# A change to a kernel

A Trainium2 kernel in raw Bass. Each change is traced through the code before it is run; then its result is given, and at the end why.

## The inputs

From the reference program:

~~~python
kernel_name = 'mk_prb_d2_jaxref_r8_4bf721'
~~~

The reference program's inputs, by name, type and shape:

~~~text
L0_attn_x: float32 [2, 1024, 512]
L0_attn_Wqkv: float32 [512, 384]
L0_attn_bqkv: float32 [384]
L0_attn_Wo: float32 [128, 512]
L0_attn_bo: float32 [512]
L0_ffn_W_res: float32 [16, 512]
L0_ffn_W_pre: float32 [4, 512]
L0_ffn_W_post: float32 [4, 512]
L0_ffn_H_res_base: float32 [4, 4]
L0_ffn_H_pre_base: float32 [4]
L0_ffn_H_post_base: float32 [4]
L0_ffn_gate: float32 [1]
L0_ffn_W_branch: float32 [128, 128]
L1_attn_Wq: float32 [4096, 512]
L1_attn_Wk_down: float32 [256, 512]
L1_attn_Wv_down: float32 [256, 512]
L1_attn_Wk_up: float32 [1024, 256]
L1_attn_Wv_up: float32 [1024, 256]
L1_attn_Wo: float32 [512, 4096]
L1_ffn_weight: float32 [512, 512]
L1_ffn_lora_A: float32 [8, 512, 16]
L1_ffn_lora_B: float32 [8, 16, 512]
L1_ffn_gw1: float32 [32, 512]
L1_ffn_gb1: float32 [32]
L1_ffn_ln_gamma: float32 [32]
L1_ffn_ln_beta: float32 [32]
L1_ffn_gw2: float32 [8, 32]
L1_ffn_gb2: float32 [8]
~~~

## The kernel

This version passes the check below. Parts that the changes do not touch are left out, as marked.

~~~python
from contextlib import ExitStack
import numpy as np
import concourse.bass as bass
from concourse import mybir
F32 = mybir.dt.float32
F32R = mybir.dt.float32r
BF16 = mybir.dt.bfloat16
ALU = mybir.AluOpType
ACT = mybir.ActivationFunctionType
AX = mybir.AxisListType
P = 128
B, S, HID = 2, 1024, 512
N = B * S
NT = N // P
TB = S // P
CH = HID // P
D = 128
LN_EPS = 1e-5
RMS_EPS = 1.1920929e-07
NS = 4
NZ = NS * NS
NLOG = NZ + 2 * NS
# ... lines 23 to 29 left out
LAT = D // 4
LATW = KV_HEADS * LAT
LC = LATW // P
KVW = KV_HEADS * D
EXP, TOPK, RANK = 8, 2, 16
GH = 4 * EXP
ALPHA = 1.0 / RANK
CAPACITY = int(3.0 * N / EXP)
# ... lines 38 to 40 left out
class Shared:
    def __init__(self, nc):
        self.nc, self.own, self.cleared = nc, [], []
    def semaphore(self, name):
        self.own.append(self.nc.alloc_semaphore(name))
# ... lines 46 to 53 left out
XT, WQ, WO, REST, SCALING, KEPT = 34, 66, 82, 98, 202, 204
def placed(nc, name, kb, shape, dt=F32):
    return nc.alloc_sbuf_tensor_at(name, shape, dt, offset=BASE + int(kb * 1024))
class Column:
    def __init__(self, nc, kb, end):
        self.nc, self.at, self.end = nc, kb, end
    def __call__(self, name, shape, dt=F32):
        kb = self.at
        bytes_ = (2 if dt == BF16 else 4) * int(np.prod(shape[1:]))
        self.at += -(-bytes_ // 32) * 32 / 1024
        assert self.at <= self.end, (name, self.at, self.end)
        return placed(self.nc, name, kb, shape, dt)
def mm3(pe, out, terms, start=True, stop=True):
    n = len(terms)
    for i, (wh, wl, xh, xl) in enumerate(terms):
        pe.matmul(out, wh, xh, start=start and i == 0, stop=False)
        pe.matmul(out, wh, xl, start=False, stop=False)
        last = pe.matmul(out, wl, xh, start=False, stop=stop and i == n - 1)
    return last
def f32(ap):
    return ap.bitcast(F32)
# ... lines 75 to 86 left out
def layer0_project(nc, a, m, bank):
    with ExitStack() as ctx:
        def sem(name):
            return m.semaphore(name)
# ... lines 91 to 97 left out
        sb = Column(nc, 196, SCALING)
# ... lines 99 to 108 left out
        xn, x1 = m.xn0, m.acc
# ... lines 110 to 112 left out
        st_done, mv_done, var_eps, rstd_ok, xn_ok = sem("a_st"), sem("a_mv"), sem("a_var"), sem("a_rstd"), sem("a_xn")
        square, rms_ok, bo_ok = sem("a_square"), sem("a_rms"), sem("a_bo")
        wl_hi, wl_lo, wq_hi, wq_lo = sem("a_wlhi"), sem("a_wllo"), sem("a_wqhi"), sem("a_wqlo")
        xT_mm, xT_hi, xT_lo = sem("a_xTmm"), sem("a_xThi"), sem("a_xTlo")
# ... lines 117 to 121 left out
        TQ = 4
# ... lines 123 to 144 left out
        def _(pool):
# ... lines 146 to 152 left out
            def rstd_of(n):
                cols = slice(TQ * n, TQ * n + TQ)
# ... lines 155 to 158 left out
            def rms_of(half):
                cols = slice(TB * half, TB * half + TB)
# ... lines 161 to 195 left out
        def _(dve):
            done = 0
            def after(ins):
                nonlocal done
                done += 1
                ins.then_inc(head_done, 1)
                dve.wait_ge(head_done, done)
# ... lines 203 to 213 left out
            def norm(t):
                if t % TQ == 0:
                    dve.wait_ge(rstd_ok, t // TQ + 1)
                    dve.wait_ge(mv_done, t + TQ)
                    if t == 3 * TQ:
                        dve.wait_ge(wq_lo, 1)
                dve.tensor_scalar(xn[:, t, :], x1[:, t, :], mv[:, t, 0:1], rstd[:, t:t + 1], ALU.subtract,
                                  ALU.mult).then_inc(xn_ok, 1)
            def low_xT(t):
                dve.wait_ge(xT_hi, t + 1)
                cols = slice(t * P, t * P + P)
                dve.tensor_tensor(xT0_l[:, :, cols], turn_bank(t)[:].rearrange("p (c t) -> p c t", c=CH),
                                  f32(xT0_h[:, :, cols]), ALU.subtract).then_inc(xT_lo, 1)
# ... lines 227 to 274 left out
        def _(act):
# ... lines 276 to 281 left out
            def high_xT(*tiles):
                for t in tiles:
                    act.wait_ge(xT_mm, t + 1)
                    act.activation(xT0_h[:, :, t * P:t * P + P], turn_bank(t)[:].rearrange("p (c t) -> p c t", c=CH),
                                   ACT.Copy).then_inc(xT_hi, 1)
# ... lines 287 to 343 left out
        def _(pe):
            pe.wait_ge(const, 5)
            def turn_x(*tiles):
                for t in tiles:
                    pe.wait_ge(xn_ok, t + 1)
                    if t >= 4:
                        pe.wait_ge(xT_lo, t - 3 if t < 10 else t - 1)
                    for c in range(CH):
                        last = pe.transpose(turn_bank(t)[:, c * P:(c + 1) * P], xn[:, t, c * P:(c + 1) * P], m.ident[:])
                    last.then_inc(xT_mm, 1)
            def product(bk, wh, wl, out, n):
                cols = slice(512 * n, 512 * n + 512)
# ... lines 356 to 371 left out
            def turn_v(n):
# ... lines 373 to 375 left out
                for k in range(TQ):
                    last = pe.transpose(bank[6][:, k * D:k * D + D], vT[:, k * P:k * P + P], m.ident[:])
                last.then_inc(v_mm, 1)
            def turn_lg(n):
# ... lines 380 to 382 left out
                for k in range(TQ):
                    last = pe.transpose(log_place(n)[:, k * NLOG:(k + 1) * NLOG], lgT[:, k * P:k * P + P], m.ident[0:NLOG, 0:NLOG])
# ... lines 385 to 419 left out
def layer0_mix(nc, a, m, bank, bank2):
    with ExitStack() as ctx:
        def sem(name):
            return m.semaphore(name)
        sb = Column(nc, 196, SCALING)
        UQ = 4
# ... lines 426 to 428 left out
        sm, row, col, lrow, lcol = m.sk_sum, m.sk_row, m.sk_col, m.sk_lrow, m.sk_lcol
# ... lines 430 to 439 left out
        xn, x1 = m.xn0, m.acc
# ... lines 441 to 448 left out
        part_ok, part_mm, added = sem("b_part"), sem("b_partmm"), sem("b_added")
        RW_MAX, RW_DONE, GATE, LATER_HEAD = 2, 5, 8, 13
        TURNS, WEIGHS = ((0, 1, 2), (3, 4), (5, 6), (7,)), ((0,), (1, 2), (3, 4), (5, 6, 7))
        FIRST_MAX, PER_UNIT = 3, 17
        BY_ACT, SHARE_SLOTS = range(TB - 3, TB), UQ
        CHUNKS = (SINKHORN_ITERS - SINKHORN_CHUNK - EARLY_HALVES // 2, SINKHORN_CHUNK)
        block = ctx.enter_context(nc.Block())
        @block.sync
        def _(sp):
# ... lines 458 to 469 left out
        def _(pool):
# ... lines 471 to 481 left out
        def _(dve):
            done = 0
            def after(ins):
                nonlocal done
                done += 1
                ins.then_inc(chain, 1)
                dve.wait_ge(chain, done)
# ... lines 489 to 526 left out
            for t in range(NT):
                at = FIRST_MAX + PER_UNIT * (t // UQ)
# ... lines 529 to 562 left out
            mixes, at = 0, 2 * sum(CHUNKS)
# ... lines 564 to 586 left out
        def _(act):
# ... lines 588 to 601 left out
            def take_y(n):
                act.wait_ge(y_mm, n + 1)
                act.activation(y[:, UQ * n:UQ * n + UQ, :].rearrange("p t d -> p (t d)"), bank[1][:], ACT.Copy).then_inc(y_ok, 1)
            def logs():
                act.wait_ge(factors, 1)
                act.activation(lrow[:], row[:], ACT.Ln).then_inc(logs_ok, 1)
                act.activation(lcol[:], col[:], ACT.Ln).then_inc(logs_ok, 1)
                act.wait_ge(z_ok, 1)
                act.activation(K[:], Z[:], ACT.Exp).then_inc(k_ok, 1)
            for unit in range(UNITS + 1):
                for qt in range(UQ):
                    if unit:
                        if qt == 0:
                            take_y(unit - 1)
                        for j in TURNS[qt]:
# ... lines 617 to 620 left out
                            act.activation(pT[:, n % PT_SLOTS, :], bank[n % 2][:], ACT.Copy).then_inc(t_ok, 1)
# ... lines 622 to 632 left out
                if unit:
                    act.wait_ge(pv_mm, TB * unit)
                    act.activation(oT[:], bank[6][:], ACT.Copy).then_inc(o_ok, 1)
# ... lines 636 to 641 left out
                if unit == 2:
                    act.wait_ge(m.ffn_in, 16 * 5)
                    for high, low in m.right[0][:-1]:
                        act.activation(high[:], f32(low[:]), ACT.Copy).then_inc(m.ffn_hi, 1)
# ... lines 646 to 656 left out
            act.activation(high[:], f32(low[:]), ACT.Copy).then_inc(m.ffn_hi, 1)
        @block.tensor
        def _(pe):
            def branch_in(n):
# ... lines 661 to 663 left out
                for k in range(UQ):
                    for j in range(NS):
                        last = pe.matmul(bank[0][:, k * P:(k + 1) * P], shares[:, k, j, :], m.ident[:], start=j == 0, stop=j == NS - 1)
                last.then_inc(xp_mm, 1)
            def branch(n):
                pe.wait_ge(xpT_ok, n + 1)
                for k in range(UQ):
                    last = pe.matmul(bank[1][:, k * P:(k + 1) * P], y[:, UQ * n + k, :], wbr[:], start=True, stop=True)
                last.then_inc(y_mm, 1)
            for unit in range(UNITS + 1):
                b, bp = unit * UQ // TB, (unit - 1) * UQ // TB
                for qt in range(UQ):
                    if unit < UNITS:
# ... lines 677 to 679 left out
                        for half in range(2):
                            ks = slice(b * S + 512 * half, b * S + 512 * half + 512)
                            last = pe.matmul(bank[2 + 2 * (t % 2) + half][:], m.q0[:, t * P:t * P + P], m.k0[:, ks], start=True, stop=True)
                        last.then_inc(s_mm, 1)
# ... lines 684 to 718 left out
            for n, t in enumerate(BY_ACT):
                for j in range(NS + 1):
                    e = (NS + 1) * n + j
                    pe.wait_ge(part_ok, NS * (e + 1))
                    if j == 0:
                        pe.matmul(bank[2 + n][:], m.ones[0:1, :], bo[:], start=True, stop=False)
                    pe.matmul(bank[2 + n][:], m.ident[:], shares[:, e % SHARE_SLOTS, :, :].rearrange("p i d -> p (i d)"), start=False,
                              stop=j == NS).then_inc(part_mm, 1)
def layer1_inputs(nc, a, m, bank, b):
    with ExitStack() as ctx:
        def sem(name):
            return m.semaphore(f"c{b}_{name}")
        def at(name, kb, shape, dt=F32):
            return placed(nc, f"{name}{b}", kb, shape, dt)
        first, final = b == 0, b == B - 1
        TQ, HALVES = 4, 2
        x1 = m.acc[:, TB * b:TB * b + TB, :]
        xT_h, xT_l = m.xT[b][:, 0], m.xT[b][:, 1]
        RIGHT = m.right[b]
        (gw1_h, gw1_l), (la_h, la_l), (lb_h, lb_l), (wf_h, wf_l), (dn_h, dn_l) = RIGHT
        up_h, up_l = at("up_h", 98, [P, 2, LC, KVW], F32R), at("up_l", 114, [P, 2, LC, KVW], F32R)
        cmp_h, cmp_l = at("cmp_h", 130, [P, 2 * LC, S], F32R), at("cmp_l", 146, [P, 2 * LC, S], F32R)
        SLOTS = 4
        xn, st_kv = at("xn1", 162, [P, TB, HID]), at("kv_out", 162, [P, SLOTS, 2, 512], F32R)
        tmpT = at("tmpT", 190, [P, S])
        tmpT_first = at("tmpT_first", 178, [P, S])
        dn_parts = tuple(x[:].rearrange("p c (g k e) -> p c g k e", g=KV_HEADS, k=2) for x in (dn_h, dn_l))
# ... lines 746 to 751 stand in the diff
        stat, mv = sb("st1", [P, TB, 6]), sb("mv1", [P, TB, 2])
        veps, rstd, mhalf = sb("veps1", [P, TB]), sb("rstd1", [P, TB]), sb("mhalf1", [P, TB])
        h, hs = sb("h", [P, TB, GH]), sb("hs", [P, TB, GH])
# ... lines 755 to 761 stand in the diff
            bo, bo_in, bo_ok = sb("bo1", [P, HID]), sem("bo_in"), sem("bo_ok")
        w_in, const, w_lo, w_hi = sem("w_in"), sem("const"), sem("w_lo"), sem("w_hi")
        p_in = [sem(f"p_in{i}") for i in range(6)]
        parts_out = sem("parts_out")
        st_done, mv_done, var_eps, rstd_ok, xn_ok = sem("st"), sem("mv"), sem("var"), sem("rstd"), sem("xn")
        xT_mm, xT_hi, xT_lo = sem("xTmm"), sem("xThi"), sem("xTlo")
        h_mm, hT_ok, ht_mm, h_ok, lr_mm, lr_ok = (sem(n) for n in ("hmm", "hT", "htmm", "h", "lrmm", "lr"))
        main_mm, main_ok = sem("main"), sem("mainok")
        chain, hvar, hrstd, diff, ediff, cnt_mm = (sem(n) for n in ("chain", "hvar", "hrstd", "diff", "ediff", "cnt"))
        dn_mm, dn_hi, dn_ok = sem("dnmm"), sem("dnhi"), sem("dnok")
# ... lines 772 to 785 stand in the diff
            sp.dma_start(small[:], a["small1"]).then_inc(w_in, 16)
            if first:
                sp.dma_start(bo[:], a["small0"][:, 3 + NLOG:SMALL0]).then_inc(bo_in, 16)
                for kv in range(2):
                    sp.dma_start(f32(up_l[:, kv, :, :]), m.up_s[:, kv, :, :]).then_inc(p_in[kv], 16)
                sp.wait_ge(w_lo, 8)
                for k, (high, low) in enumerate(RIGHT):
                    sp.dma_start(m.parts[k][:, 0], f32(high[:])).then_inc(parts_out, 16)
                    sp.dma_start(m.parts[k][:, 1], f32(low[:])).then_inc(parts_out, 16)
                sp.wait_ge(w_lo, 16)
                for k, up in enumerate((up_h, up_l)):
                    sp.dma_start(m.up_parts[:, k], f32(up[:])).then_inc(parts_out, 16)
            else:
                for k in (3, 0, 1, 4, 2):
                    for j, part in enumerate(RIGHT[k]):
                        sp.dma_start(f32(part[:]), m.parts[k][:, j]).then_inc(p_in[k], 16)
                for k, up in enumerate((up_h, up_l)):
                    sp.dma_start(f32(up[:]), m.up_parts[:, k]).then_inc(p_in[5], 16)
            for w, (kind, i, n) in enumerate(ups):
                sp.wait_ge(kv_lo, w + 1)
                if kind == "k":
                    sp.dma_start(m.k_s[b * KV_HEADS + n, :, :, i * 512:i * 512 + 512], f32(st_kv[:, w % SLOTS])).then_inc(stored[w % SLOTS], 16)
                else:
                    dst = m.v_s[b, :, :, i, 4 * n:4 * n + 4, :].rearrange("p k g d -> p k (g d)")
# ... lines 810 to 826 stand in the diff
                sp.wait_ge(parts_out, 16 * 12)
                sp.wait_ge(spilled, 16)
        @block.gpsimd
        def _(pool):
            pool.memset(mhalf[:], -0.5).then_inc(const, 1)
            for e in range(EXP):
                pool.memset(rev[:, :, e:e + 1], float(EXP - e)).then_inc(const, 1)
            pool.wait_ge(const, 1 + EXP)
            def split_low(high, low):
                pool.tensor_tensor(low, f32(low), f32(high), ALU.subtract).then_inc(w_lo, 1)
            for n in range(HALVES):
                if first:
                    pool.wait_ge(m.ffn_hi, 5)
                    for c in (2 * n, 2 * n + 1):
                        split_low(wf_h[:, c], wf_l[:, c])
                cols = slice(TQ * n, TQ * n + TQ)
                pool.wait_ge(mv_done, TQ * (n + 1))
                pool.tensor_scalar(veps[:, cols], mv[:, cols, 1], 1.0, LN_EPS, ALU.mult, ALU.add).then_inc(var_eps, 1)
                pool.wait_ge(var_eps, n + 1)
                pool.tensor_tensor(rstd[:, cols], veps[:, cols], mhalf[:, cols], ALU.pow).then_inc(rstd_ok, 1)
            if first:
                for high, low in ((gw1_h, gw1_l), (la_h, la_l), (dn_h, dn_l), (lb_h, lb_l)):
                    split_low(high[:], low[:])
                for kv in range(2):
                    pool.wait_ge(p_in[kv], 16)
                    for c in range(LC):
                        for k in range(2):
                            ks = slice(512 * k, 512 * k + 512)
                            pool.tensor_tensor(up_h[:, kv, c, ks], f32(up_l[:, kv, c, ks]), m.zero[:].to_broadcast([P, 512]), ALU.add).then_inc(w_hi, 1)
                            pool.wait_ge(w_hi, 4 * kv + 2 * c + k + 1)
                            pool.tensor_tensor(up_l[:, kv, c, ks], f32(up_l[:, kv, c, ks]), f32(up_h[:, kv, c, ks]), ALU.subtract).then_inc(w_lo, 1)
                pool.wait_ge(bo_in, 16)
                for t in range(TB, NT):
                    pool.tensor_tensor(m.acc[:, t, :], m.acc[:, t, :], bo[:], ALU.add).then_inc(bo_ok, 1)
# ... lines 861 to 865 left out
        def latent_parts(d, bk):
            pr, n = downs[d]
            for half in range(2):
                for odd in range(2):
                    rows = slice(odd * 64, odd * 64 + 64)
                    cols = slice((2 * pr + half) * P + n * 64, (2 * pr + half) * P + n * 64 + 64)
                    src = bk[half * 64:half * 64 + 64, :].rearrange("p (t r q) -> p r q t", r=4, q=2)[:, :, odd, :]
                    yield cmp_h[rows, :, cols], cmp_l[rows, :, cols], src
        @block.vector
        def _(dve):
            def stats(n):
                for t in range(TQ * n, TQ * n + TQ):
                    dve.bn_stats(stat[:, t, :], x1[:, t, :]).then_inc(st_done, 1)
# ... lines 879 to 881 left out
            def norm(t):
                dve.wait_ge(rstd_ok, t // TQ + 1)
                dve.wait_ge(mv_done, t // TQ * TQ + TQ)
                dve.tensor_scalar(xn[:, t, :], x1[:, t, :], mv[:, t, 0:1], rstd[:, t:t + 1], ALU.subtract,
                                  ALU.mult).then_inc(xn_ok, 1)
            def low_xT(t):
                dve.wait_ge(xT_hi, t + 1)
# ... lines 889 to 898 stand in the diff
            def low_latent(d):
                dve.wait_ge(dn_hi, d + 1)
                for high, low, src in latent_parts(d, bank[DOWN_BANKS[d % 3]]):
                    last = dve.tensor_tensor(low, src, f32(high), ALU.subtract)
                last.then_inc(dn_ok, 1)
# ... lines 904 to 910 stand in the diff
                steps += 1
                ins.then_inc(chain, 1)
                dve.wait_ge(chain, steps)
            wide = lambda x: x.unsqueeze(2).to_broadcast([P, TB, GH])
            along = lambda x: x.unsqueeze(1).to_broadcast([P, TB, GH])
            bc = lambda x: x.unsqueeze(2).to_broadcast([P, TB, EXP])
            def gating():
                dve.wait_ge(h_ok, HALVES)
# ... lines 919 to 921 left out
                after(dve.tensor_tensor(h[:], h[:], wide(hstat[:, 0, :]), ALU.subtract))
# ... lines 923 to 942 left out
                for k in range(TOPK):
# ... lines 944 to 949 left out
                    after(dve.tensor_tensor(pick[:, :, k, :], score[:], bc(best[:]), ALU.is_equal))
                    if k + 1 < TOPK:
                        after(dve.scalar_tensor_tensor(out=gates[:], in0=pick[:, :, k, :], scalar=-1e38, in1=gates[:],
                                                       op0=ALU.mult, op1=ALU.add))
                    yield
                dve.tensor_tensor(best[:], top[:, 1, :], top[:, 0, :], ALU.subtract).then_inc(diff, 1)
                after(dve.tensor_reduce(m.counts[:, b], pick.rearrange("p t k e -> p (k e) t"), AX.X, ALU.add))
                if final:
                    dve.tensor_tensor(m.counts[:, 0], m.counts[:, 0], m.counts[:, 1], ALU.add).then_inc(diff, 1)
# ... lines 959 to 961 left out
                after(dve.tensor_scalar(tg[:, 0, :], tg[:, 1, :], 1.0, None, ALU.add))
                after(dve.reciprocal(tg[:, 0, :], tg[:, 0, :]))
                yield
                after(dve.tensor_tensor(tg[:, 1, :], tg[:, 1, :], tg[:, 0, :], ALU.mult))
                for k in range(TOPK):
                    after(dve.tensor_tensor(pick[:, :, k, :], pick[:, :, k, :], bc(tg[:, k, :]), ALU.mult))
# ... lines 968 to 1027 stand in the diff
                act.wait_ge(xT_mm, t + 1)
                act.activation(xT_h[:, :, t * P:t * P + P], bank[t % 2][:].rearrange("p (c t) -> p c t", c=CH),
                               ACT.Copy).then_inc(xT_hi, 1)
            def hidden(n):
                act.wait_ge(h_mm, n + 1)
                if n:
                    act.wait_ge(ht_mm, n)
                act.activation(hT[:], bank[2][0:GH, :], ACT.Identity, bias=gb1).then_inc(hT_ok, 1)
                act.wait_ge(lr_mm, n + 1)
                act.activation(tmpT[:, 512 * n:512 * n + 512], bank[3][:], ACT.Copy).then_inc(lr_ok, 1)
            def high_latent(d):
                act.wait_ge(dn_mm, d + 1)
# ... lines 1040 to 1071 stand in the diff
                pe.wait_ge(xn_ok, t + 1)
                if t >= 2:
                    pe.wait_ge(xT_lo, t - 1)
# ... lines 1075 to 1089 stand in the diff
                if n:
                    pe.wait_ge(hT_ok, n)
                    pe.wait_ge(lr_ok, n)
                elif first:
                    pe.wait_ge(w_lo, 6)
                else:
                    pe.wait_ge(p_in[0], 32)
                    pe.wait_ge(p_in[1], 32)
                for bk, (high, low), done in ((2, (gw1_h, gw1_l), h_mm), (3, (la_h, la_l), lr_mm)):
                    mm3(pe, bank[bk][:], [(high[:, c, :], low[:, c, :], xT_h[:, c, cols], xT_l[:, c, cols])
                                          for c in range(CH)]).then_inc(done, 1)
            def turn_h(n):
                pe.wait_ge(hT_ok, n + 1)
                if n:
                    pe.wait_ge(h_ok, n)
                for k in range(TQ):
                    last = pe.transpose(bank[7][:, k * GH:(k + 1) * GH], hT[:, k * P:(k + 1) * P], m.ident[0:GH, 0:GH])
                last.then_inc(ht_mm, 1)
            def down(d):
# ... lines 1109 to 1115 stand in the diff
                w = lambda x, c: x[:, c, 2 * pr:2 * pr + 2, :, :].rearrange("p g k e -> p (g k e)")
                x = lambda x, c: x[:, c, n * 512:n * 512 + 512]
                mm3(pe, bank[DOWN_BANKS[d % 3]][:], [(w(dn_parts[0], c), w(dn_parts[1], c), x(xT_h, c), x(xT_l, c))
                                                     for c in range(CH)]).then_inc(dn_mm, 1)
            def up(w):
                kind, i, n = ups[w]
                if w == 0:
                    pe.wait_ge(dn_ok, len(downs))
                    pe.wait_ge(lr_ok, HALVES)
# ... lines 1125 to 1132 stand in the diff
                    ks, ts = slice(n * D, n * D + D), slice(i * 512, i * 512 + 512)
                    terms = [(up_h[:, 0, c, ks], up_l[:, 0, c, ks], cmp_h[:, c, ts], cmp_l[:, c, ts]) for c in range(LC)]
                else:
                    if first and i == 0:
# ... lines 1137 to 1185 stand in the diff
            return m.semaphore(f"{name}{b}")
        HALF = S // 2
        ITERS = KV_HEADS
        named = Column(nc, REST, KEPT)
        def sb(name, shape, dt=F32):
            return named(f"{name}{b}", shape, dt)
        xT = m.xT[b]
        wq, wo, wq_in, wq_ok, wo_in = m.wq[b], m.wo[b], m.wq_in[b], m.wq_ok[b], m.wo_in[b]
        keys = sb("keys", [P, 2, S], F32R)
        vals = sb("vals", [P, 2, TB, D], F32R)
        q = sb("q", [P, 2, REP, S], F32R)
        probs = [sb("probs_even", [P, REP, S]), sb("probs_odd", [P, REP, S - P])]
        causal = sb("causal", [P, S], BF16)
        PT_SLOTS = 3
        pT = sb("pT", [P, PT_SLOTS, 2, REP * P], F32R)
        oT = sb("oT", [P, 2, 2, REP * P], F32R)
        free = sb("free", [P, 4])
        nmax, rsum, rinv = (sb(n, [P, TB, REP]) for n in ("nmax", "rsum", "rinv"))
# ... lines 1204 to 1239 left out
        def q_bank(k, first=False):
# ... lines 1241 to 1251 left out
        def steps(last):
# ... lines 1253 to 1294 left out
            for u in range(1, TB):
                n = TB - u + 1
                turns = [("turn", u - 1, k) for k in range(n)]
                rest = []
                for k in range(n):
                    rest += turns[k + LAG:k + LAG + 1] + [("weigh", u - 1, k)]
                first, second = len(rest) // 3, len(rest) * 2 // 3
# ... lines 1302 to 1352 left out
        def _(sp):
# ... lines 1354 to 1403 left out
        def _(pool):
# ... lines 1405 to 1469 left out
        def _(dve):
            def query_low(k, n, first=False):
                h, cols = q_place(k)
# ... lines 1473 to 1497 left out
            def body(it, last):
                for kind, *arg in steps(last):
# ... lines 1500 to 1506 left out
                    if kind == "max":
                        h = arg[1]
                        off, n, _ = columns(u)
# ... lines 1510 to 1547 left out
        def _(act):
            def query_high(k, n, first=False):
                h, cols = q_place(k)
                act.wait_ge(q_mm, n)
                act.activation(q[:, 0, h, cols], q_bank(k, first), ACT.Copy, scale=SCALE).then_inc(q_hi, 1)
            def body(it, last):
                for kind, *arg in steps(last):
                    u = arg[0]
                    if kind == "probs":
                        h = arg[1]
                        off, n, _ = columns(u)
# ... lines 1559 to 1569 left out
                    elif kind == "heads":
                        act.wait_ge(pv_mm, it * TILES + (PV0 + first_tile(u + 1)))
                        act.activation(oT[:, u % 2, 0, :], bank[O_BANK], ACT.Copy).then_inc(o_hi, 1)
# ... lines 1573 to 1588 left out
        def _(pe):
            def queries(k, chunks, first=False):
                h, cols = q_place(k)
# ... lines 1592 to 1594 left out
            def body(it, last):
                for kind, *arg in steps(last):
                    u = arg[0]
                    if kind == "scores":
# ... lines 1599 to 1609 left out
                        slot = bank2[2 * (h % 2)]
# ... lines 1611 to 1639 left out
                    elif kind == "project":
# ... lines 1641 to 1646 left out
                        mm3(pe, w_bank(u), [(oT[:, u % 2, 0, h * P:(h + 1) * P], oT[:, u % 2, 1, h * P:(h + 1) * P],
                                             wo[:, 0, h, :], wo[:, 1, h, :]) for h in range(REP)]).then_inc(w_mm, 1)
                    elif kind == "query":
# ... lines 1650 to 1653 left out
                        elif u >= REP:
                            if u == REP:
                                pe.wait_ge(wq_ok, it * CH + 2 * CH)
                            pe.wait_ge(x_add, it * TB + (X0 + int(u) - 1))
                        if u < QS - 1:
                            queries(u, range(CH)).then_inc(q_mm, 1)
                        elif u == QS - 1:
                            queries(u, range(1))
                        else:
                            queries(int(u), range(1, CH)).then_inc(q_mm, 1)
            pe.wait_ge(wq_ok, CH)
            for k in range(REP):
                queries(REP + k, range(CH), True).then_inc(q_mm, 1)
# ... lines 1667 to 1669 left out
def program(nc, a, out):
    with ExitStack() as ctx:
        psum = ctx.enter_context(nc.psum_tensor("psum", [P, 8 * 512], F32))
        bank = [psum[:, 512 * i:512 * i + 512] for i in range(8)]
        bank2 = [psum[:, 512 * i:512 * i + 1024] for i in range(7)]
        m = Shared(nc)
        m.acc = placed(nc, "acc", 0, [P, NT, HID])
        consts = Column(nc, 32, XT)
        m.ident, m.ones, m.zero = consts("ident", [P, P]), consts("ones", [P, P]), consts("zero", [P, 1])
# ... lines 1679 to 1684 left out
        m.pick, m.counts = kept("pick", [P, B, TB, TOPK, EXP]), kept("counts", [P, B, TOPK * EXP])
        m.allowed = kept("allowed", [P, TOPK, EXP])
# ... lines 1687 to 1691 left out
        m.wq_s, m.wo_s = internal("wq_copy", (KV_HEADS, P, CH, REP * D)), internal("wo_copy", (KV_HEADS, P, REP, HID))
# ... lines 1693 to 1696 left out
        m.parts = [internal("gw1_parts", (P, 2, CH, P)), internal("la_parts", (P, 2, CH, P)), internal("lb_parts", (P, 2, HID)),
                   internal("wf_parts", (P, 2, CH, HID)), internal("dn_parts", (P, 2, CH, HID))]
        m.up_parts = internal("up_parts", (P, 2, 2, LC, KVW))
        m.k_s = internal("k_parts", (B * KV_HEADS, P, 2, S))
        m.v_s = internal("v_parts", (B, P, 2, TB, KV_HEADS, D))
# ... lines 1702 to 1704 left out
        m.w_hi, m.wq_in, m.wq_ok, m.wo_in = ([ctx.enter_context(nc.semaphore(f"{n}{b}")) for b in range(B)]
                                             for n in ("w_hi", "wq_in", "wq_ok", "wo_in"))
        m.xn0 = placed(nc, "xn0", 98, [P, NT, HID])
        m.q0, m.k0, m.v0 = placed(nc, "q0", 130, [P, N]), placed(nc, "k0", 138, [P, N]), placed(nc, "v0", 146, [P, NT, D])
        m.logits = placed(nc, "logits", 194, [P, NT, NLOG])
        m.xT, m.wq, m.wo, m.right = [], [], [], []
        for b in range(B):
            m.xT.append(placed(nc, f"xT{b}", XT, [P, 2, CH, S], F32R))
            m.wq.append(placed(nc, f"wq{b}", WQ, [P, 2, CH, REP * D], F32R))
            m.wo.append(placed(nc, f"wo{b}", WO, [P, 2, REP, HID], F32R))
            places = ((178, "gw1", [P, CH, P]), (182, "la", [P, CH, P]), (186, "lb", [P, HID]), (WO, "wf", [P, CH, HID]),
# ... lines 1716 to 1724 stand in the diff
        m.end_stage()
        for b in range(B):
            layer1_inputs(nc, a, m, bank, b)
            m.end_stage()
            layer1_attention(nc, a, m, bank, bank2, out, b)
            if b < B - 1:
                m.end_stage()
def laid_out(x):
# ... lines 1733 to 1739 left out
    G = KV_HEADS
    base = np.concatenate([x["L0_ffn_H_res_base"].reshape(-1), x["L0_ffn_H_pre_base"], x["L0_ffn_H_post_base"]])
    w_log = np.concatenate([x["L0_ffn_W_res"], x["L0_ffn_W_pre"], x["L0_ffn_W_post"]]).T
    down = np.stack([x["L1_attn_Wk_down"], x["L1_attn_Wv_down"]]).reshape(2, G, LAT, HID).transpose(3, 1, 0, 2)
# ... lines 1744 to 1778 left out
~~~

## The check

Each version is built for the chip and then run in the instruction-level simulator with its race detector on. The run must end, and the outputs must be finite and agree with the reference within bounds. A version can fail by a data race, a semaphore race, a deadlock, NaN or inf, wrong values, a read of memory that it has not written, or a refusal by the build. The simulator fills memory that was never written with NaN and refuses most reads of bytes that still belong to an earlier tile.

## Change 1, to the kernel above

~~~diff
--- before.py
+++ after.py
@@ -746,6 +746,14 @@
         col = Column(nc, 194, KEPT)
         sb = lambda name, shape, dt=F32: col(f"{name}{b}", shape, dt)
         small = sb("small1", [P, SMALL1])
+        tw_h = [at(f"tw_h{i}_", 182 + 2 * i, [P, 512], F32R) for i in range(2)]
+        if final:
+            wexp = sb("wexp", [P, TQ, EXP, RANK])
+        tw, tw_l = [], []
+        for n in range(4):
+            kb = (178, 190)[n // 2] + n % 2 * 2
+            tw.append(at(f"tw{n}_", kb, [P, 512]))
+            tw_l.append(at(f"tw_l{n}_", kb, [P, 512], F32R))
         gamma, beta = small[:, 0:GH], small[:, GH:2 * GH]
         gw2 = small[:, 2 * GH:2 * GH + EXP * GH].rearrange("p (e g) -> p e g", e=EXP)
         gb2, gb1 = small[:, SMALL1 - EXP - 1:SMALL1 - 1], small[0:GH, SMALL1 - 1:SMALL1]
@@ -755,7 +763,6 @@
         hstat = sb("hstat", [P, 3, TB])
         gates, score, rev = sb("gates", [P, TB, EXP]), sb("score", [P, TB, EXP]), sb("rev", [P, TB, EXP])
         top, best, tg = sb("top", [P, TOPK, TB]), sb("best", [P, TB]), sb("tg", [P, TOPK, TB])
-        allowed = sb("allowed", [P, TOPK, EXP])
         hT = sb("hT", [GH, 512])
         pick = m.pick[:, b]
         if first:
@@ -772,14 +779,21 @@
         kv_mm, kv_hi, kv_lo = sem("kvmm"), sem("kvhi"), sem("kvlo")
         stored = [sem(f"stored{i}") for i in range(SLOTS)]
         spilled, tmp_in = sem("spilled"), sem("tmp_in")
-        wx_ok, wx_mm, tw_ok, tw_hi, tw_lo, lora_mm, lora_ok = (
-            sem(n) for n in ("wx", "wxmm", "tw", "twhi", "twlo", "lora", "loraok"))
+        wx_ok, wx_mm, tw_ok, tw_hi, tw_lo = (sem(n) for n in ("wx", "wxmm", "tw", "twhi", "twlo"))
         downs = [(pr, n) for n in range(2) for pr in range(KV_HEADS // 2)]
         up_keys = [(n, hk) for n in range(2) for hk in range(KV_HEADS)]
         up_vals = [(j, n) for j in range(TB) for n in range(2)]
         ups = [("k", *u) for u in up_keys] + [("v", *u) for u in up_vals]
-        DOWN_BANKS, UP_BANKS, MAIN_BANKS = (6, 0, 1), (6, 0, 1, 2, 3, 7), (4, 5)
-        GATE_EXP = 18
+        DOWN_BANKS, MAIN_BANKS, SHARE_BANK = (6, 0, 1), (4, 5), 0
+        UP_BANKS = (6, 0, 1, 2, 3, 7) if first else (6, 1, 2, 3, 7)
+        UB = len(UP_BANKS)
+        GATE_EXP = 8 if first else 12
+        MAINS = TB if first else 6
+        SUMS = [("main", t) for t in range(MAINS)]
+        if final:
+            SUMS += [("lora", t) for t in range(TB + MAINS)] + [("both", t) for t in range(MAINS, TB)]
+        TOTAL = len(SUMS)
+        place_of = {what: p for p, what in enumerate(SUMS)}
         block = ctx.enter_context(nc.Block())
         @block.sync
         def _(sp):
@@ -810,17 +824,17 @@
                     sp.dma_start(dst, f32(st_kv[:, w % SLOTS])).then_inc(stored[w % SLOTS], 16)
                 if w == 8:
                     sp.wait_ge(dn_mm, len(downs))
-                    sp.wait_ge(main_mm, TB)
                     if first:
                         sp.wait_ge(parts_out, 16 * 12)
                     sp.dma_start(f32(m.wq[b][:, 1]), m.wq_s[0]).then_inc(m.wq_in[b], 16)
-                    sp.dma_start(f32(m.wo[b][:, 1]), m.wo_s[0]).then_inc(m.wo_in[b], 16)
                 if w == 2:
                     if first:
                         sp.wait_ge(lr_ok, HALVES)
                         sp.dma_start(m.tmp_s, tmpT[:]).then_inc(spilled, 16)
                     else:
                         sp.dma_start(tmpT_first[:], m.tmp_s).then_inc(tmp_in, 16)
+            sp.wait_ge(main_mm, TOTAL)
+            sp.dma_start(f32(m.wo[b][:, 1]), m.wo_s[0]).then_inc(m.wo_in[b], 16)
             for i in range(SLOTS):
                 sp.wait_ge(stored[i], 16 * len(range(i, len(ups), SLOTS)))
             if first:
@@ -889,10 +903,14 @@
                 cols = slice(t * P, t * P + P)
                 dve.tensor_tensor(xT_l[:, :, cols], bank[t % 2][:].rearrange("p (c t) -> p c t", c=CH),
                                   f32(xT_h[:, :, cols]), ALU.subtract).then_inc(xT_lo, 1)
-            def add_main(t):
-                dve.wait_ge(main_mm, t + 1)
-                dve.wait_ge(xn_ok, t + 1)
-                dve.tensor_tensor(x1[:, t, :], x1[:, t, :], bank[MAIN_BANKS[t % 2]][:], ALU.add).then_inc(main_ok, 1)
+            def add_sum(p):
+                kind, t = SUMS[p]
+                x = m.acc[:, t, :] if kind == "lora" else x1[:, t, :]
+                dve.wait_ge(main_mm, p + 1)
+                dve.wait_ge(xn_ok, t + 1 if kind != "lora" else TB)
+                if kind == "lora" and t >= TB:
+                    dve.wait_ge(main_ok, place_of["main", t - TB] + 1)
+                dve.tensor_tensor(x, x, bank[MAIN_BANKS[p % 2]][:], ALU.add).then_inc(main_ok, 1)
             def hidden(n):
                 dve.wait_ge(ht_mm, n + 1)
                 dve.tensor_copy(h[:, TQ * n:TQ * n + TQ, :], bank[7][:, 0:TQ * GH].rearrange("p (t g) -> p t g", t=TQ)).then_inc(h_ok, 1)
@@ -904,7 +922,7 @@
             def low_kv(w):
                 slot = w % SLOTS
                 dve.wait_ge(kv_hi, w + 1)
-                dve.tensor_tensor(st_kv[:, slot, 1, :], bank[UP_BANKS[w % 6]], f32(st_kv[:, slot, 0, :]), ALU.subtract).then_inc(kv_lo, 1)
+                dve.tensor_tensor(st_kv[:, slot, 1, :], bank[UP_BANKS[w % UB]], f32(st_kv[:, slot, 0, :]), ALU.subtract).then_inc(kv_lo, 1)
             steps = 0
             def after(ins):
                 nonlocal steps
@@ -968,60 +986,80 @@
                     yield
             stats(0)
             stats(1)
+            def weigh_picks(k):
+                weigh = m.allowed[:, k, :].unsqueeze(1).unsqueeze(1).to_broadcast([P, B, TB, EXP])
+                after(dve.tensor_tensor(m.pick[:, :, :, k, :], m.pick[:, :, :, k, :], weigh, ALU.mult))
+            def allow():
+                dve.wait_ge(cnt_mm, 1)
+                after(dve.tensor_scalar(m.allowed[:].rearrange("p k e -> p (k e)"), bank[MAIN_BANKS[0]][:, 0:TOPK * EXP], float(CAPACITY), ALPHA,
+                                        ALU.is_le, ALU.mult))
+                weigh_picks(0)
+            def join_picks():
+                weigh_picks(1)
+                dve.tensor_tensor(m.pick[:, :, :, 0, :], m.pick[:, :, :, 0, :], m.pick[:, :, :, 1, :], ALU.add).then_inc(diff, 1)
+            def weigh_low_rank(n):
+                dve.wait_ge(wx_mm, n + 1)
+                if n == 0:
+                    dve.wait_ge(tmp_in, 16)
+                if n == 2:
+                    dve.wait_ge(lr_ok, HALVES)
+                dve.tensor_tensor(tw[n][:], tw[n][:], bank[SHARE_BANK][:], ALU.mult).then_inc(tw_ok, 1)
+            def low_rank_low(n):
+                dve.wait_ge(tw_hi, n + 1)
+                dve.tensor_tensor(tw_l[n][:], tw[n][:], f32(tw_h[n % 2][:]), ALU.subtract).then_inc(tw_lo, 1)
             for t in range(TQ):
                 norm(t)
             low_xT(0)
             low_xT(1)
-            for t in range(TB):
-                if t + TQ < TB:
-                    norm(t + TQ)
-                if t + 2 < TB:
-                    low_xT(t + 2)
-                if t < 4:
-                    add_main(t)
-                if t == 6:
-                    hidden(0)
-            for d in range(len(downs)):
-                low_latent(d)
+            norm(4)
+            low_xT(2)
+            add_sum(0)
+            norm(5)
+            low_xT(3)
+            add_sum(1)
+            norm(6)
+            low_xT(4)
+            hidden(0)
+            norm(7)
+            low_xT(5)
+            add_sum(2)
+            low_xT(6)
+            add_sum(3)
+            low_xT(7)
+            low_latent(0)
+            low_latent(1)
             hidden(1)
             rest = gating()
-            for t in range(TQ, TB):
-                add_main(t)
+            next(rest)
+            for d in range(2, len(downs)):
+                low_latent(d)
                 next(rest)
+            for p in range(TQ, MAINS):
+                add_sum(p)
+                next(rest)
+                next(rest)
+            added = MAINS
             for w in range(len(ups)):
                 low_kv(w)
                 next(rest, None)
-            for _ in rest:
-                pass
+                if final:
+                    if w == 15:
+                        allow()
+                    if w == 16:
+                        join_picks()
+                    if w in (19, 22, 27, 30):
+                        weigh_low_rank((19, 22, 27, 30).index(w))
+                    if w in (21, 24, 29):
+                        low_rank_low((21, 24, 29).index(w))
+                    if w in (23, 25, 26, 28, 31):
+                        add_sum(added)
+                        added += 1
+            assert next(rest, None) is None
             if final:
-                weigh = lambda k: m.allowed[:, k, :].unsqueeze(1).unsqueeze(1).to_broadcast([P, B, TB, EXP])
-                dve.wait_ge(cnt_mm, 1)
-                after(dve.tensor_scalar(m.allowed[:].rearrange("p k e -> p (k e)"), bank[4][:, 0:TOPK * EXP], float(CAPACITY), ALPHA,
-                                        ALU.is_le, ALU.mult))
-                for k in range(TOPK):
-                    after(dve.tensor_tensor(m.pick[:, :, :, k, :], m.pick[:, :, :, k, :], weigh(k), ALU.mult))
-                after(dve.tensor_tensor(m.pick[:, :, :, 0, :], m.pick[:, :, :, 0, :], m.pick[:, :, :, 1, :], ALU.add))
-                for n in range(2 * HALVES):
-                    if n:
-                        dve.wait_ge(wx_mm, n)
-                    src = m.pick[:, n // 2, n % 2 * TQ:n % 2 * TQ + TQ, 0, :]
-                    dve.tensor_copy(m.wexp[:], src.unsqueeze(3).to_broadcast([P, TQ, EXP, RANK])).then_inc(wx_ok, 1)
-                    dve.wait_ge(wx_mm, n + 1)
-                    if n == 0:
-                        dve.wait_ge(tmp_in, 16)
-                    if n == 2:
-                        dve.wait_ge(lr_ok, HALVES)
-                    if n:
-                        dve.wait_ge(tw_lo, n)
-                    src = (tmpT_first, tmpT)[n // 2][:, n % 2 * 512:n % 2 * 512 + 512]
-                    dve.tensor_tensor(m.tw[:], src, bank[0][:], ALU.mult).then_inc(tw_ok, 1)
-                    dve.wait_ge(tw_hi, n + 1)
-                    dve.tensor_tensor(m.tw_l[:], m.tw[:], f32(m.tw_h[:]), ALU.subtract).then_inc(tw_lo, 1)
-                    for t in range(TQ * n, TQ * n + TQ):
-                        dve.wait_ge(lora_mm, t + 1)
-                        if t == 0:
-                            dve.wait_ge(main_ok, TB)
-                        dve.tensor_tensor(m.acc[:, t, :], m.acc[:, t, :], bank[MAIN_BANKS[t % 2]][:], ALU.add).then_inc(lora_ok, 1)
+                add_sum(added)
+                low_rank_low(3)
+                for p in range(added + 1, TOTAL):
+                    add_sum(p)
         @block.scalar
         def _(act):
             def high_xT(t):
@@ -1040,32 +1078,42 @@
                 for high, _, src in latent_parts(d, bank[DOWN_BANKS[d % 3]]):
                     last = act.activation(high, src, ACT.Copy)
                 last.then_inc(dn_hi, 1)
+            def spread(n):
+                act.wait_ge(diff, 3)
+                if n:
+                    act.wait_ge(wx_mm, n)
+                src = m.pick[:, n // 2, n % 2 * TQ:n % 2 * TQ + TQ, 0, :]
+                act.activation(wexp[:], src.unsqueeze(3).to_broadcast([P, TQ, EXP, RANK]), ACT.Copy).then_inc(wx_ok, 1)
+            def low_rank_high(n):
+                act.wait_ge(tw_ok, n + 1)
+                if n >= 2:
+                    act.wait_ge(main_mm, place_of["lora", TQ * (n - 2) + TQ - 1] + 1)
+                act.activation(tw_h[n % 2][:], tw[n][:], ACT.Copy).then_inc(tw_hi, 1)
             act.wait_ge(w_in, 16)
-            for t in range(TQ + 2):
+            for t in range(TQ):
                 high_xT(t)
-            high_xT(6)
-            high_xT(7)
             hidden(0)
-            for d in range(TQ):
-                high_latent(d)
+            for t in range(TQ, TB):
+                high_xT(t)
+            high_latent(0)
             hidden(1)
-            for d in range(TQ, 2 * TQ):
+            for d in range(1, 2 * TQ):
                 high_latent(d)
             for w in range(len(ups)):
                 slot = w % SLOTS
                 act.wait_ge(kv_mm, w + 1)
                 if w >= SLOTS:
                     act.wait_ge(stored[slot], 16 * (w // SLOTS))
-                act.activation(st_kv[:, slot, 0, :], bank[UP_BANKS[w % 6]], ACT.Copy).then_inc(kv_hi, 1)
+                act.activation(st_kv[:, slot, 0, :], bank[UP_BANKS[w % UB]], ACT.Copy).then_inc(kv_hi, 1)
                 if w == GATE_EXP:
                     act.wait_ge(diff, 1)
                     act.activation(tg[:, 1, :], best[:], ACT.Exp).then_inc(ediff, 1)
+                if final and w in (17, 19, 24, 27):
+                    spread((17, 19, 24, 27).index(w))
+                if final and w in (20, 23, 28):
+                    low_rank_high((20, 23, 28).index(w))
             if final:
-                for n in range(2 * HALVES):
-                    act.wait_ge(tw_ok, n + 1)
-                    if n:
-                        act.wait_ge(lora_mm, TQ * n)
-                    act.activation(m.tw_h[:], m.tw[:], ACT.Copy).then_inc(tw_hi, 1)
+                low_rank_high(3)
         @block.tensor
         def _(pe):
             def turn_x(t):
@@ -1075,15 +1123,35 @@
                 for c in range(CH):
                     last = pe.transpose(bank[t % 2][:, c * P:(c + 1) * P], xn[:, t, c * P:(c + 1) * P], m.ident[:])
                 last.then_inc(xT_mm, 1)
-            def main(t):
-                pe.wait_ge(xT_lo, t + 1)
-                if t == 0:
-                    pe.wait_ge(w_lo, 4) if first else pe.wait_ge(p_in[3], 32)
-                if t >= 2:
-                    pe.wait_ge(main_ok, t - 1)
+            def sums(p):
+                kind, t = SUMS[p]
                 ts = slice(t * P, t * P + P)
-                mm3(pe, bank[MAIN_BANKS[t % 2]][:], [(xT_h[:, c, ts], xT_l[:, c, ts], wf_h[:, c, :], wf_l[:, c, :])
-                                                     for c in range(CH)]).then_inc(main_mm, 1)
+                if p >= 2:
+                    pe.wait_ge(main_ok, p - 1)
+                if kind != "lora":
+                    pe.wait_ge(xT_lo, t + 1)
+                    if p == 0:
+                        pe.wait_ge(w_lo, 4) if first else pe.wait_ge(p_in[3], 32)
+                    last = mm3(pe, bank[MAIN_BANKS[p % 2]][:], [(xT_h[:, c, ts], xT_l[:, c, ts], wf_h[:, c, :], wf_l[:, c, :]) for c in range(CH)],
+                               stop=kind == "main")
+                if kind != "main":
+                    tile = t if kind == "lora" else TB + t
+                    n, cols = tile // TQ, slice(tile % TQ * P, tile % TQ * P + P)
+                    pe.wait_ge(tw_lo, n + 1)
+                    if tile == 0:
+                        pe.wait_ge(p_in[2], 32)
+                    last = mm3(pe, bank[MAIN_BANKS[p % 2]][:], [(tw_h[n % 2][:, cols], tw_l[n][:, cols], lb_h[:], lb_l[:])], start=kind == "lora")
+                last.then_inc(main_mm, 1)
+            def count():
+                pe.wait_ge(diff, 2)
+                pe.matmul(bank[MAIN_BANKS[0]][:, 0:TOPK * EXP], m.ones[:], m.counts[:, 0], start=True, stop=True).then_inc(cnt_mm, 1)
+            def turn_shares(n):
+                pe.wait_ge(wx_ok, n + 1)
+                if n:
+                    pe.wait_ge(tw_ok, n)
+                for k in range(TQ):
+                    last = pe.transpose(bank[SHARE_BANK][:, k * P:(k + 1) * P], wexp[:, k, :, :].rearrange("p e r -> p (e r)"), m.ident[:])
+                last.then_inc(wx_mm, 1)
             def products(n):
                 cols = slice(512 * n, 512 * n + 512)
                 pe.wait_ge(xT_lo, TQ * (n + 1))
@@ -1109,7 +1177,9 @@
                 pr, n = downs[d]
                 if d == 0:
                     pe.wait_ge(w_lo, 7) if first else pe.wait_ge(p_in[4], 32)
-                if d < 3:
+                if d == 0:
+                    pe.wait_ge(xT_lo, TQ)
+                elif d < 3:
                     pe.wait_ge(xT_lo, TB)
                 else:
                     pe.wait_ge(dn_ok, d - 2)
@@ -1125,8 +1195,8 @@
                     pe.wait_ge(h_ok, HALVES)
                     if not first:
                         pe.wait_ge(p_in[5], 32)
-                if w >= 6:
-                    pe.wait_ge(kv_lo, w - 5)
+                if w >= UB:
+                    pe.wait_ge(kv_lo, w - UB + 1)
                 if kind == "k":
                     if first and i == 0 and n in (0, 4):
                         pe.wait_ge(w_lo, 11 + n // 4)
@@ -1137,49 +1207,42 @@
                         pe.wait_ge(w_lo, 16)
                     ts, vs = slice(i * P, i * P + P), slice(n * 512, n * 512 + 512)
                     terms = [(cmp_h[:, LC + c, ts], cmp_l[:, LC + c, ts], up_h[:, 1, c, vs], up_l[:, 1, c, vs]) for c in range(LC)]
-                mm3(pe, bank[UP_BANKS[w % 6]], terms).then_inc(kv_mm, 1)
+                mm3(pe, bank[UP_BANKS[w % UB]], terms).then_inc(kv_mm, 1)
             turn_x(0)
             turn_x(1)
-            for t in range(TQ):
-                main(t)
-                turn_x(t + 2)
+            sums(0)
+            turn_x(2)
+            sums(1)
+            turn_x(3)
+            products(0)
+            turn_x(4)
+            sums(2)
+            turn_x(5)
+            turn_h(0)
             turn_x(6)
+            sums(3)
             turn_x(7)
-            products(0)
-            for d in range(TQ):
+            down(0)
+            products(1)
+            down(1)
+            turn_h(1)
+            for d in range(2, len(downs)):
                 down(d)
-                if d == 0:
-                    turn_h(0)
-            products(1)
-            for d in range(TQ, 2 * TQ):
-                down(d)
-                if d == TQ:
-                    turn_h(1)
-            for t in range(TQ, TB):
-                main(t)
+            for p in range(TQ, MAINS):
+                sums(p)
+            made = MAINS
             for w in range(len(ups)):
                 up(w)
-            if final:
-                pe.wait_ge(diff, 2)
-                pe.matmul(bank[4][:, 0:TOPK * EXP], m.ones[:], m.counts[:, 0], start=True, stop=True).then_inc(cnt_mm, 1)
-                for n in range(2 * HALVES):
-                    pe.wait_ge(wx_ok, n + 1)
-                    if n:
-                        pe.wait_ge(tw_ok, n)
-                    else:
-                        pe.wait_ge(kv_lo, len(ups))
-                    for k in range(TQ):
-                        last = pe.transpose(bank[0][:, k * P:(k + 1) * P], m.wexp[:, k, :, :].rearrange("p e r -> p (e r)"), m.ident[:])
-                    last.then_inc(wx_mm, 1)
-                    pe.wait_ge(tw_lo, n + 1)
-                    if n == 0:
-                        pe.wait_ge(p_in[2], 32)
-                    for t in range(TQ * n, TQ * n + TQ):
-                        k = t % TQ
-                        if t >= 2:
-                            pe.wait_ge(lora_ok, t - 1)
-                        ts = slice(k * P, k * P + P)
-                        mm3(pe, bank[MAIN_BANKS[t % 2]][:], [(m.tw_h[:, ts], m.tw_l[:, ts], lb_h[:], lb_l[:])]).then_inc(lora_mm, 1)
+                if final:
+                    if w == 13:
+                        count()
+                    if w in (18, 21, 26, 29):
+                        turn_shares((18, 21, 26, 29).index(w))
+                    if w in (22, 24, 25, 27, 30):
+                        sums(made)
+                        made += 1
+            for p in range(made, TOTAL):
+                sums(p)
 def layer1_attention(nc, a, m, bank, bank2, out, b):
     with ExitStack() as ctx:
         def sem(name):
@@ -1716,9 +1779,6 @@
                       (WQ, "dn", [P, CH, HID]))
             m.right.append([tuple(placed(nc, f"{name}_{part}{b}", kb + k * shape[-1] * (shape[1] if len(shape) > 2 else 1) / 256, shape, F32R)
                                   for k, part in enumerate("hl")) for kb, name, shape in places])
-        late = Column(nc, 130, 146)
-        m.wexp, m.tw = late("wexp", [P, TB // 2, EXP, RANK]), late("tw", [P, 512])
-        m.tw_h, m.tw_l = late("tw_h", [P, 512], F32R), late("tw_l", [P, 512], F32R)
         layer0_project(nc, a, m, bank)
         m.end_stage()
         layer0_mix(nc, a, m, bank, bank2)
~~~

### Trace

1. The hunks in order.
 - Buffers: `tw_h` pair at 182 and 184 KiB, `tw`/`tw_l` at 178, 180, 190, 192, `wexp` in the final column; local `allowed` goes.
 - Names: `lora_mm`/`lora_ok` go; `SHARE_BANK` 0; five `UP_BANKS` when final; `GATE_EXP` 8 or 12; the `SUMS` list.
 - SP: the `wq` load loses its `main_mm` wait; the `wo` load moves behind `main_mm` TOTAL.
 - DVE: `add_sum`, new schedule, tail spread into the `ups` loop.
 - ACT: `spread`, `low_rank_high`, new order.
 - PE: `sums`, `count`, `turn_shares`, `down(0)` waiting on 4 tiles, `w - UB + 1`.
 - Program: the shared `late` column goes.

2. Space. Does `wexp` fit 194..204? It is 4·8·16·4 = 2048 bytes and exists only when `final`; `bo1`, 512·4 = 2048 bytes, exists only when `first`. `allowed` frees 64 bytes. The final column therefore needs no more than the first one already needed. `m.allowed` comes from the kept column and stays.

3. Aliases. `tw[0]`, `tw[1]` cover `tmpT_first` (178..182), and `tw[2]`, `tw[3]` cover `tmpT` (190..194). Who writes them before `tw[n][:] * bank`? For n=0, `tmp_in` 16; for n=2, `lr_ok` HALVES. Both writers use the older names over the same bytes. `tw_h` at 182..186 lies on `la`, whose last readers precede `up(0)` on PE. `tw_l[n]` is written in place over `tw[n]`, after `tw_hi` n+1, so ACT has read it. `lb` at 186..190 is untouched.

4. SP. `wf` sits at WO, 82..98, and `dn` at WQ, 66..82. The `wq` load lands on `dn` only, and `dn_mm` 8 is still awaited. The `wo` load lands on `wf`, last read by the final "both" sums, and waits `main_mm` TOTAL. TOTAL is 8, or 6+14+2 = 22. No sum needs SP at that point, so no cycle arises.

5. Opening order. PE: turns 0, 1, sum 0, turn 2, sum 1, turn 3, `products(0)`. The latter needs `xT_lo` 4; DVE reaches `low_xT(3)` after `add_sum(0)`, which needs `main_mm` 1, already issued. ACT `hidden(0)` follows `high_xT(3)` and gets `h_mm` 1, `lr_mm` 1. `sums(2)` needs `main_ok` 1, and `turn_h(0)` gets `hT_ok` 1. `turn_x(6)` needs `xT_lo` 5: DVE does `add_sum(1)` (needing `main_mm` 2), then `low_xT(4)`, with `xT_hi` 5 from ACT after `hidden(0)`. `turn_x(7)` needs `xT_lo` 6, which comes after DVE `hidden(0)` with `ht_mm` 1. It runs through.

6. `down(0)` uses columns 0..511 and bank 6, so four tiles suffice. `down(1)` uses bank 0, a turn bank, but waits `xT_lo` 8. ACT `hidden(1)` after `high_latent(0)` needs `products(1)`, which PE issues right after `down(0)`. DVE's `low_latent(1)` needs `dn_hi` 2, which follows ACT's `hidden(1)`. DVE `hidden(1)` needs `turn_h(1)`, issued after `down(1)`. `down(3)` waits `dn_ok` 1. No cycle.

7. Gating steps. Does ACT's wait on `diff` still meet DVE in time? Before: 4 calls, then GATE_EXP 18, so the `diff` call D must be at most 4+19 = 23, since ACT stops before `kv_hi` 20. Now: first, 1+6+8 = 15 calls plus 9 = 24; final, 1+6+4 = 11 plus 13 = 24. D ≤ 23 satisfies both. The opposite direction concerns the `ediff` wait: ACT at w=8 needs the store of w=4, so the wait must not fall before call 20; at w=12 it needs `low_kv(8)`, again call 20. The old code implied at least 19. The exact number is in omitted lines; one call of unresolved difference remains.

8. After D the printed tail holds about three further yields, so `pick` is weighted by about call 27. `join_picks` at w=16 comes after 11+17 = 28 calls. Multiplications by gate and by `allowed` commute, so only the join needs that order. The final `assert` allows up to 42 yields, or 46 in the first pass.

9. Final `ups`, PE against ACT and DVE. `count` after up(13) waits `diff` 2, produced by call ≤ 23, after `low_kv(11)`. Bank 4's previous reader `add_sum(4)` precedes it on DVE. `allow` at w=15 gets `cnt_mm` 1.
 - `spread(0)` after w=17 waits `diff` 3: gate difference, count sum, join, three increments, all DVE.
 - `turn_shares(0)` after up(18); `weigh_low_rank(0)` after `low_kv(19)`; `low_rank_high(0)` after w=20; `low_rank_low(0)` after 21; `sums(6)` after up(22) needs `main_ok` 5 and `tw_lo` 1; `add_sum(6)` after 23.
 - Middle: `sums(7)`, `sums(8)`, `sums(9)` after 24, 25, 27 need `main_ok` 6, 7, 8, from `add_sum(5)`, `(6)`, `(7)`, the last two after 23 and 25. `turn_shares(2)` after 26 needs `wx_ok` 3 (ACT, w=24) and `tw_ok` 2.
 - `low_rank_high(2)` after 28 needs `main_mm` 10, that is `sums(9)`, issued after 27. So `tw_h[0]` is free.

10. End of the run. `sums(10)` after 30 needs `main_ok` 9, from `add_sum(8)` after 26. `low_rank_high(3)` needs `main_mm` 14, so `sums(13)`, which waits `main_ok` 12, so `add_sum(11)`. DVE issues `add_sum(11)` before `low_rank_low(3)`; that gap is exactly wide enough. `sums(18)` onwards wait `tw_lo` 4.

11. Banks. Five up banks (6, 1, 2, 3, 7): up(w) waits `kv_lo` w-4, the tile that used the same bank. Bank 0 is last read for down(7), closed by `dn_ok` 8. `turn_shares(n)` waits `tw_ok` n, closing the DVE read. `sums(6)` overwrites the count in bank 4 after `tw_lo` 1, later than `allow` on DVE. The Trainium skill says two engines on one bank and quadrant collide; these waits keep them apart.

12. Values and legality. "lora" covers tiles 0..13 and "both" tiles 14 and 15, each once; "both" continues its group with `start=False` and closes it there. `lora` t ≥ 8 waits for its main add. `spread` writes [P,4,8,16] on ACT from a broadcast SBUF read, with `wexp` freed by `wx_mm` n. GpSimd gets no new PSUM operand.

13. Forecast. The riskiest new access is the reuse of `tw_h[n % 2]`, closed by the `place_of["lora", ...]` wait; the leftover doubt is the omitted yield count of step 7. Nothing printed produces a fault, so a pass is expected.

Verdict before the run: it passes the check (chance of passing: 84 in 100).

### Result

The version read memory that it had not written, or went out of bounds.

~~~text
RuntimeError: Attempt to read data for sbuf tensor tw0_1_11433 (id: 153) accessed memory that's potentially conflicting with
  - tmpT_first1_11428 (line 56, 
~~~

## Trying a fix

The message, cut after `(line 56,`, says that a read of `tw0_1` met bytes belonging to `tmpT_first1`; line 56 is given for the latter. Both tensors start at 178 KiB. SP fills `tmpT_first` from `m.tmp_s` at w = 2, and `weigh_low_rank(0)` waits for `tmp_in` 16, so the data has landed. But the changed `tensor_tensor` reads `tw[n][:]`, a name through which nothing has written. The old code read a slice of `(tmpT_first, tmpT)`. The same slip stands for `tw[1]`, and for `tw[2]` and `tw[3]` over `tmpT`, filled by ACT's `hidden`. A repair has to read through the name that was written. Making each `tw[n]` a slice of those tensors mends all four at the allocation and keeps the product and its readers under one name.

~~~diff
--- before.py
+++ after.py
@@ -753,5 +753,5 @@
         for n in range(4):
             kb = (178, 190)[n // 2] + n % 2 * 2
-            tw.append(at(f"tw{n}_", kb, [P, 512]))
+            tw.append((tmpT_first, tmpT)[n // 2][:, n % 2 * 512:n % 2 * 512 + 512])
             tw_l.append(at(f"tw_l{n}_", kb, [P, 512], F32R))
         gamma, beta = small[:, 0:GH], small[:, GH:2 * GH]
~~~

The slices cover the same bytes as before, 178 to 182 and 190 to 194 KiB, so no space or wait count changes. The multiply, ACT's high part and the subtraction now read through the tensor that was written. The remaining risk is `low_rank_low`, which reads a slice and writes the separately named `tw_l[n]` over it in one instruction; its readers then find their own bytes. Later faults in the final schedule could have been hidden, since the run stopped at the first weighing. Chance of passing: 80 in 100.

The patched version passed the check.

The run confirms that reading through slices of `tmpT_first` and `tmpT` satisfies the check, and that `low_rank_low` may read a slice and write `tw_l[n]` over it. The patch quiets the check: the same bytes are read and written under the same waits as before. It gives up no part of the change, and the printed code shows no further place to mend. The patched version was not run on a chip.

## Why change 1 failed

The check's own text covers the case: most reads of bytes that still belong to an earlier tile are refused, whatever the waits say. Before the change, `src` named the written tensors and the product went into the separate `m.tw`. By the code a chip would read the right data, ordered by the `tmp_in` and `lr_ok` waits, so the repair does not change what the read fetches.

The trace in hindsight. Step 3 went wrong. It stood on the fault, noting "Both writers use the older names over the same bytes", and closed it with `tmp_in` and `lr_ok`. Those waits settle order; the step assumed that order is enough and did not ask whether a read through a new tensor may see bytes written through an old one. The separate placement `at(f"tw{n}_", kb, [P, 512])`, with no write through `tw` before the in-place multiply, should have raised that question.

Step 13 rested on step 3 when it said that nothing printed produces a fault: the placement of `tw[n]` and the multiply that reads it first are both printed in the diff. It also named the wrong access as riskiest: `tw_h[n % 2]` is written by ACT under its own name before PE reads it.

The final counts of calls in step 7 and the waits in step 10 hold on recounting. Step 8 misread the `assert`, with no effect on this failure: the printed `yield` lines are bare, so `next(rest, None)` gives None at a yield as well as at the end, and the line enforces no limit on them. The patched version passed with the rest of the schedule as the change left it, so the run shows no second fault.

To carry over. When a change places a new tensor over the bytes of an old one, find the first access through the new name: if it is a read, this checker refuses it in most cases, even when a semaphore orders it after the old name's write. A slice of the original tensor reaches the same bytes and passes.
